# A change to a kernel

A Trainium2 kernel in raw Bass. Each change is traced through the code before it is run; then its result is given, and at the end why.

## The inputs

From the reference program:

~~~python
kernel_name = 'mk_recurrent_d2_jaxref_r8_ce2b8d'
~~~

The reference program's inputs, by name, type and shape:

~~~text
L0_attn_x: float32 [4, 1024, 256]
L0_attn_Wq: float32 [256, 256]
L0_attn_bq: float32 [256]
L0_attn_Bq: float32 [16, 256]
L0_attn_Aq: float32 [256, 16]
L0_attn_Wk: float32 [256, 256]
L0_attn_bk: float32 [256]
L0_attn_Bk: float32 [16, 256]
L0_attn_Ak: float32 [256, 16]
L0_attn_Wv: float32 [256, 256]
L0_attn_bv: float32 [256]
L0_attn_Bv: float32 [16, 256]
L0_attn_Av: float32 [256, 16]
L0_attn_Wo: float32 [256, 256]
L0_attn_bo: float32 [256]
L0_attn_Bo: float32 [16, 256]
L0_attn_Ao: float32 [256, 16]
L0_ffn_gate_w: float32 [32, 256]
L0_ffn_gate_bias: float32 [32]
L0_ffn_fc1_w: float32 [128, 256]
L0_ffn_fc2_w: float32 [256, 128]
L0_ffn_w1: float32 [32, 128, 128]
L0_ffn_w2: float32 [32, 128, 128]
L0_ffn_shared_up_w: float32 [512, 256]
L0_ffn_shared_down_w: float32 [256, 512]
L1_attn_Wq: float32 [2048, 256]
L1_attn_Wk: float32 [2048, 256]
L1_attn_Wv: float32 [2048, 256]
L1_attn_Wo: float32 [256, 2048]
L1_attn_bo: float32 [256]
L1_ffn_w1: float32 [704, 256]
L1_ffn_w2: float32 [704, 256]
L1_ffn_w3: float32 [256, 704]
~~~

## The kernel

This version passes the check below. Parts that the changes do not touch are left out, as marked.

~~~python
from contextlib import ExitStack
import numpy as np
import concourse.bass as bass
from concourse import mybir
F32 = mybir.dt.float32
FR = mybir.dt.float32r
BF16 = mybir.dt.bfloat16
ALU = mybir.AluOpType
ACT = mybir.ActivationFunctionType
AX = mybir.AxisListType
B, L, D = 4, 1024, 256
NTOK = B * L
CH = 512
NCH = NTOK // CH
E = 32
H0, D0 = 16, 16
H1, D1 = 32, 64
FF = 704
EPS = 1e-5
class Chain:
    def __init__(self, sem):
        self.sem, self.n, self.ops = sem, 0, []
    def __call__(self, fn, *waits, inc=True):
        self.ops.append((fn, waits, self.sem if inc else None, 1))
        self.n += inc
        return (self.sem, self.n)
    def dma(self, slot, out, in_, *waits):
        slot.n += 16
        self.ops.append((lambda e: e.dma_start(out, in_), waits, slot.sem, 16))
        return (slot.sem, slot.n)
    def wait(self, *waits):
        self.ops.append((None, waits, None, 0))
    def play(self, eng):
        met = {}
        def need(w):
            if w is None:
                return
            if isinstance(w, list):
                for x in w:
                    need(x)
                return
            sem, value = w
            if met.get(id(sem), 0) < value:
                eng.wait_ge(sem, value)
                met[id(sem)] = value
        for fn, waits, sem, by in self.ops:
            for w in waits:
                need(w)
            if fn is not None:
                ins = fn(eng)
                if sem is not None:
                    ins.then_inc(sem, by)
class Slot:
    def __init__(self, sem):
        self.sem, self.n = sem, 0
class Buf:
    def __init__(self, ap, slot=None):
        self.ap, self.slot, self.free, self.ready = ap, slot, [], []
class Ring:
    def __init__(self, bufs):
        self.bufs, self.at = bufs, 0
    def take(self):
        b = self.bufs[self.at % len(self.bufs)]
        self.at += 1
        return b
class Phase:
    def __init__(self, nc, name):
        self.nc, self.name, self.ctx = nc, name, ExitStack()
        self.count = 0
    def __enter__(self):
        self.ctx.__enter__()
        self.T, self.V, self.S, self.G, self.Q = (
            Chain(self.sem(f"q{x}")) for x in ("pe", "ve", "ac", "po", "sp"))
        return self
    def sem(self, name):
        return self.ctx.enter_context(self.nc.semaphore(f"{self.name}_{name}"))
    def slot(self):
        self.count += 1
        return Slot(self.sem(f"d{self.count}"))
    def sb(self, name, shape, dt=F32):
        return self.ctx.enter_context(self.nc.sbuf_tensor(f"{self.name}_{name}", shape, dt))
    def ring(self, name, n, shape, dt=F32, dma=False):
        return Ring([Buf(self.sb(f"{name}{i}", shape, dt), self.slot() if dma else None) for i in range(n)])
    def play(self):
        with self.nc.Block() as block:
            for on, chain in ((block.sync, self.Q), (block.gpsimd, self.G), (block.scalar, self.S),
                              (block.tensor, self.T), (block.vector, self.V)):
                on(chain.play)
    def __exit__(self, *a):
        return self.ctx.__exit__(*a)
def mm(out, lhsT, rhs, start, stop):
    return lambda e: e.matmul(out, lhsT, rhs, start=start, stop=stop)
def act(out, in_, func, **kw):
    return lambda e: e.activation(out, in_, func, **kw)
def tt(out, a, b, op):
    return lambda e: e.tensor_tensor(out, a, b, op)
def ts(out, a, s1, s2, op0, op1=None):
    if op1 is None:
        return lambda e: e.tensor_scalar(out, a, s1, s2, op0)
    return lambda e: e.tensor_scalar(out, a, s1, s2, op0, op1)
def stt(out, a, s, b, op0, op1):
    return lambda e: e.scalar_tensor_tensor(out=out, in0=a, scalar=s, in1=b, op0=op0, op1=op1)
def copy(out, in_):
    return lambda e: e.tensor_copy(out, in_)
def spread(ap, axis, n):
    x = ap.unsqueeze(axis)
    shape = list(x.shape)
    shape[axis] = n
    return x.broadcast_to(shape)
def tr(out, in_, ident):
    return lambda e: e.transpose(out, in_, ident)
def mm3(T, out, lh, ll, rh, rl, first, last, *waits):
    T(mm(out, lh, rh, first, False), *waits, inc=False)
    T(mm(out, lh, rl, False, False), inc=False)
    return T(mm(out, ll, rh, False, last), inc=last)
def split(P, n, h, l, src, *waits):
    a = P.V(copy(h, src), *waits)
    return P.V(tt(l, src, h.bitcast(F32), ALU.subtract), a)
def setup(nc, A, M):
    with Phase(nc, "s") as P:
        T, V, S, Q = P.T, P.V, P.S, P.Q
# ... lines 122 to 172 left out
def norm(P, M, xt, n, out, st, *waits):
    V, G = P.V, P.G
# ... lines 175 to 180 left out
        ms.append(V(lambda e, i=i: e.bn_aggr(mv[:, i, :], stats[:, i, :]), ms[i]))
    a = V(ts(var[:, 0:n], mv[:, 0:n, 1], EPS, None, ALU.add), ms)
    a = G(tt(rstd[:, 0:n], var[:, 0:n], M["half"][:, 0:n], ALU.pow), a)
    done = []
    for i in range(n):
        done.append(V(ts(out[:, i, :], xt[:, i, :], mv[:, i, 0:1], rstd[:, i:i + 1], ALU.subtract, ALU.mult), a))
    st.free = done
    return done
def first_half(nc, A, M, X):
    with Phase(nc, "f") as P:
        T, V, S, G, Q = P.T, P.V, P.S, P.G, P.Q
# ... lines 192 to 228 left out
        def load(c):
            b = xts.take()
            b.ready = [Q.dma(b.slot, b.ap[:, :, :], x_t[c], b.free)]
            return b
        loaded = {0: load(0)}
        def do_front(c):
# ... lines 235 to 328 left out
            C = lambda n: g["cc"][:, :, n]
            W = lambda n: g["wn"][:, :, n]
# ... lines 331 to 378 left out
            def up(e):
                pb = hb.take()
                m = mm3(T, pb.ap, M["w1_h"][:, e, :], M["w1_l"][:, e, :], lh.ap[:, :], ll.ap[:, :], True, True,
                        pb.free, lat)
                rl, sq = rls.take(), sqs.take()
                a = S(act(rl.ap[:, :], pb.ap, ACT.Relu), m, rl.free)
                pb.free = [a]
                a = S(act(sq.ap[:, :], rl.ap[:, :], ACT.Square), a, sq.free)
                rl.free = [a]
                sq.ready = [a]
                return sq, m
# ... lines 390 to 440 left out
def first_attention(nc, A, M, X):
    QP = (0, 0, 1, 1, 0, 2)
    KP = (0, 1, 0, 1, 2, 0)
    KS, KX = 96, 99
    with Phase(nc, "a") as P:
        T, V, S, G, Q = P.T, P.V, P.S, P.G, P.Q
# ... lines 447 to 450 left out
        turn = [1]
        def spare():
            return pv_[1 - turn[0]]
# ... lines 454 to 472 left out
        units = [(b, g) for b in range(B) for g in range(4)]
        vbuf = {}
        def load(u):
# ... lines 476 to 491 left out
            return q6, k6
        def maxima(q6, k6, half):
            mx, nm = mxs.take(), nms.take()
            got = []
            def piece(j, t, h):
                pb = sb_.take()
                m = T(mm(pb.ap, q6.ap[0:KS, half, j, t * 128:(t + 1) * 128], k6.ap[0:KS, j, h * CH:(h + 1) * CH],
                         True, True), q6.ready, k6.ready, pb.free)
                v = V(lambda e: e.tensor_reduce(mx.ap[:, j * 4 + t, h:h + 1], pb.ap, AX.X, ALU.max, negate=True),
                      m, mx.free)
                pb.free = [v]
                got.append(v)
            def both():
                v = V(tt(nm.ap[:, :], mx.ap[:, :, 0], mx.ap[:, :, 1], ALU.min), got, nm.free)
                mx.free = nm.ready = [v]
# ... lines 507 to 523 left out
            return [lambda j=j, t=t, h=h: piece(j, t, h) for j in range(4) for t in range(4)
                    for h in range(2)], both, rows
        def finish(b, half, oT, ready, place):
            out = []
            def load_x(t):
                xb = xbs.take()
                xb.ready = [Q.dma(xb.slot, xb.ap[:, :], A["x"][b * L + t * 128:b * L + (t + 1) * 128, :], xb.free)]
                return xb
# ... lines 532 to 546 left out
            def two(t):
                xb, av, v = hold[t]
                pb = place()
                for k in range(2):
                    m = T(tr(pb.ap[:, k * 128:(k + 1) * 128], av.ap[:, k * 128:(k + 1) * 128], ident[:, :]),
                          v, pb.free)
                av.free = [m]
                aT = aTs.take()
                a = S(act(aT.ap[:, :, :], pb.ap[:, 0:256].rearrange("p (k t) -> p k t", k=2), ACT.Copy), m, aT.free)
                pb.free = [a]
                hold[t] = [xb, aT, a]
# ... lines 558 to 577 left out
        bufs = [load(0), load(1)]
# ... lines 579 to 612 left out
        side = []
        oT, done = oTs.take(), [[], []]
# ... lines 615 to 651 left out
def gate_network(nc, A, M, X):
    with Phase(nc, "n") as P:
        T, V, S, G, Q = P.T, P.V, P.S, P.G, P.Q
        ps, ident = M["ps"], M["ident"]
        fq = [P.sb(f"fq{i}", [128, 2, 768], FR) for i in range(2)]
# ... lines 657 to 678 left out
        for i in range(3):
            w = raw[i][:, :, :].rearrange("p a b -> p (a b)")
            o = (fq[i] if i < 2 else f3)[:, :, :].rearrange("p a b -> p (a b)")
            n = V(ts(neg[i][:, :], w, thr[:, 1, i:i + 1], None, ALU.is_lt), b_)
            wq.append(V(stt(o, w, thr[:, 0, i:i + 1], neg[i][:, :], ALU.is_gt, ALU.subtract), n, a))
        misc = Ring([Buf(ps[:, i, :]) for i in (1, 2)])
        ab = Ring([Buf(ps[:, i, :]) for i in (3, 4, 5, 6)])
# ... lines 686 to 688 left out
        xns = P.ring("xn", 2, [128, 4, 256])
        xTh = P.ring("xTh", 2, [128, 2, CH], FR, dma=True)
        xTl = P.ring("xTl", 2, [128, 2, CH], FR, dma=True)
        sgs = P.ring("sg", 3, [128, CH])
        hds = P.ring("hd", 2, [128, 6, CH])
        gqs = P.ring("gq", 2, [128, 2, 256], dma=True)
        x1s = [P.slot() for _ in range(4)]
# ... lines 696 to 698 left out
        def do_front(c):
            xt = M["g"][:, 4 * c:4 * c + 4, :]
            xn, st = xns.take(), sts.take()
            ms = norm(P, M, xt, 4, xn.ap, st, xn.free)
            xh, xl = xTh.take(), xTl.take()
            xr, used = [], []
            for k in range(2):
                pb = misc.take()
                for i in range(4):
                    m = T(tr(pb.ap[:, i * 128:(i + 1) * 128], xn.ap[:, i, k * 128:(k + 1) * 128], ident[:, :]),
                          ms, pb.free)
                used.append(m)
                a = S(act(xh.ap[:, k, :], pb.ap, ACT.Copy), m, xh.free)
                v = V(tt(xl.ap[:, k, :], pb.ap, xh.ap[:, k, :].bitcast(F32), ALU.subtract), a, xl.free)
                pb.free = [v]
                xr += [a, v]
            xn.free = used
            for s, x in ((0, xh), (1, xl)):
                x.store = Q.dma(x.slot, X["xT"][s, :, :, c * CH:(c + 1) * CH].rearrange("k p t -> p k t"),
                                x.ap[:, :, :].bitcast(F32), xr)
                stores.append(x.store)
            front[c] = (xh, xl, xr)
        def do_body(c):
            xh, xl, xr = front.pop(c)
            hd = hds.take()
            hm = []
            for n in range(6):
                o = slice(n * 128, (n + 1) * 128)
                pa = []
                for f in range(2):
                    pb = ab.take()
                    for k in range(2):
                        T(mm(pb.ap, fq[f][:, k, o], xh.ap[:, k, :], k == 0, False), xr, wq, pb.free, inc=False)
                        m = T(mm(pb.ap, fq[f][:, k, o], xl.ap[:, k, :], False, k == 1), inc=k == 1)
                    pa.append((pb, m))
                sg = sgs.take()
                a = S(act(sg.ap[:, :], pa[0][0].ap, ACT.Sigmoid), pa[0][1], sg.free)
                pa[0][0].free = [a]
                v = V(tt(hd.ap[:, n, :], pa[1][0].ap, sg.ap[:, :], ALU.mult), a, pa[1][1], hd.free)
                pa[1][0].free = sg.free = [v]
                hm.append(v)
            xh.free, xl.free = [m, xh.store], [m, xl.store]
            return hd, hm
        def do_tail(c, hd, hm):
            for j in range(2):
                pb = fb.take()
                for i in range(2):
                    t = slice((2 * j + i) * 128, (2 * j + i + 1) * 128)
                    for n in range(6):
                        m = T(mm(pb.ap[:, i * 256:(i + 1) * 256], hd.ap[:, n, t], f3[:, n, :], n == 0, n == 5),
                              hm, pb.free)
                sg, gq = sgs.take(), gqs.take()
                a = S(act(sg.ap[:, :], pb.ap, ACT.Sigmoid), m, sg.free)
                v = V(tt(gq.ap[:, :, :].rearrange("p i d -> p (i d)"), pb.ap, sg.ap[:, :], ALU.mult), a, gq.free)
                pb.free = sg.free = [v]
                r = c * CH + j * 256
                gq.free = [Q.dma(gq.slot, X["g2"][r:r + 256, :].rearrange("(i p) d -> p i d", p=128),
                                 gq.ap[:, :, :], v)]
# ... lines 757 to 770 left out
def second_attention(nc, A, M, X, out):
    NP = H1 // 2
    NQ = L // 128
    with Phase(nc, "b") as P:
        T, V, S, G, Q = P.T, P.V, P.S, P.G, P.Q
        ps, ident = M["ps"], M["ident"]
        bank = [Buf(ps[:, i, :]) for i in range(8)]
        s_ = Ring(bank[0:3])
        pj = Ring(bank[3:5])
        t_ = Ring(bank[5:7])
        o_ = Ring(bank[7:8])
        cos, sin = P.sb("cos", [128, L]), P.sb("sin", [128, L])
        bob = P.sb("bob", [128, 256])
        maskf = P.sb("maskf", [128, 128])
        mask = P.sb("mask", [128, 128], BF16)
        identb = P.sb("identb", [128, 128], BF16)
        xThl = Ring([Buf((P.sb(f"xh{i}", [128, 2, L], FR), P.sb(f"xl{i}", [128, 2, L], FR)), P.slot())
                     for i in range(2)])
        raws = P.ring("raw", 2, [128, 2, 256], dma=True)
        whs = P.ring("wh", 2, [128, 2, 256], FR)
        wls = P.ring("wl", 2, [128, 2, 256], FR)
        vraws = P.ring("vraw", 1, [128, 2, 256], dma=True)
        vhs = P.ring("vh", 1, [128, 2, 256], FR)
        vls = P.ring("vl", 1, [128, 2, 256], FR)
        qfs = P.ring("qf", 2, [128, L])
        rts = P.ring("rt", 2, [128, L], dma=True)
        qps = P.ring("qp", 2, [128, L])
        kds = P.ring("kd", 2, [128, 2, L])
        vvs = P.ring("vv", 2, [128, NQ, 256])
        pps = P.ring("pp", 5, [128, 2, 256])
        pts = P.ring("pt", 5, [128, 4, 128])
        gps = P.ring("gp", 4, [128, L])
        oT = P.sb("oT", [128, NP // 2, L])
        oT_free = [[[], []] for _ in range(NP // 2)]
        wos = P.ring("wo", 1, [128, NP // 2, 256], dma=True)
        sac = P.sb("sac", [128, NQ, 256])
        nms = P.ring("nm", 8, [128, 2])
# ... lines 808 to 813 left out
        c0 = P.slot()
        Q.dma(c0, cos[:, :], A["cos"])
        Q.dma(c0, sin[:, :], A["sin"])
        Q.dma(c0, maskf[:, :], A["mask"])
        mc = Q.dma(c0, bob[:, :], A["bo1"].partition_broadcast(128))
        mk = [V(copy(mask[:, :], maskf[:, :]), mc), V(copy(identb[:, :], ident[:, :]))]
        for b in kds.bufs:
            b.ready = [V(lambda e, b=b: e.memset(b.ap[0:64, 1, :], 0.0)),
                       V(lambda e, b=b: e.memset(b.ap[64:128, 0, :], 0.0))]
        for b in pps.bufs:
            b.ready = [G(lambda e, b=b: e.memset(b.ap[:, :, 0:64], 0.0))]
        stores = []
        w_qk = {n: A[f"W1{n}T"].rearrange("(c p) o -> p c o", p=128) for n in "qkv"}
        wo_t = A["W1oT"].rearrange("(n p) o -> p n o", p=128)
        def load_x(b):
            x = xThl.take()
            for s in range(2):
                x.ready = [Q.dma(x.slot, x.ap[s][:, :, :].bitcast(F32),
                                 X["xT"][s, :, :, b * L:(b + 1) * L].rearrange("k p t -> p k t"), x.free)]
            return x
        def load_w(p, with_v):
            r = raws.take()
            Q.dma(r.slot, r.ap[:, :, 0:128], w_qk["q"][:, :, p * 128:(p + 1) * 128], r.free)
            m = Q.dma(r.slot, r.ap[:, :, 128:256], w_qk["k"][:, :, p * 128:(p + 1) * 128], r.free)
            h, l = whs.take(), wls.take()
            a = G(ts(r.ap[:, :, 0:128], r.ap[:, :, 0:128], 0.125, 1.0, ALU.mult, ALU.mult), m)
            a = G(ts(h.ap[:, :, :], r.ap[:, :, :], 1.0, 1.0, ALU.mult, ALU.mult), a, h.free)
            a2 = G(tt(l.ap[:, :, :], r.ap[:, :, :], h.ap[:, :, :].bitcast(F32), ALU.subtract), a, l.free)
            r.free = [a2]
            h.ready = l.ready = [a, a2]
            vw = None
            if with_v:
                r = vraws.take()
                m = Q.dma(r.slot, r.ap[:, :, :], w_qk["v"][:, :, p * 128:(p + 2) * 128], r.free)
                vh, vl = vhs.take(), vls.take()
                a = G(ts(vh.ap[:, :, :], r.ap[:, :, :], 1.0, 1.0, ALU.mult, ALU.mult), m, vh.free)
                a2 = G(tt(vl.ap[:, :, :], r.ap[:, :, :], vh.ap[:, :, :].bitcast(F32), ALU.subtract), a, vl.free)
                r.free = [a2]
                vh.ready = [a, a2]
                vw = (vh, vl)
            return h, l, vw
        def project(x, w, p, res):
            h, l, vw = w
            xh, xl = x.ap
            out = []
            def qk(n, f, half):
                pb = pj.take()
                o = slice(n * 128, (n + 1) * 128)
                t = slice(half * CH, (half + 1) * CH)
                for k in range(2):
                    m = mm3(T, pb.ap, h.ap[:, k, o], l.ap[:, k, o], xh[:, k, t], xl[:, k, t], k == 0, k == 1,
                            x.ready, h.ready, pb.free)
                a = S(act(f.ap[:, t], pb.ap, ACT.Copy), m, f.free)
                pb.free = [a]
                f.got.append(a)
                h.free = l.free = x.used = [m]
            def turn(f):
                rt = rts.take()
                for i in range(4):
                    j = i ^ 1
                    rt.ready = [Q.dma(rt.slot, rt.ap[32 * i:32 * i + 32, :], f.ap[32 * j:32 * j + 32, :],
                                      f.got, rt.free)]
                f.rt = rt
            def rope(n, f):
                rt = f.rt
                g = G(tt(rt.ap[:, :], rt.ap[:, :], sin[:, :], ALU.mult), rt.ready)
                v = V(tt(f.ap[:, :], f.ap[:, :], cos[:, :], ALU.mult), rt.ready, mc)
                f.add = [g, v]
            def add(n, f):
                rt = f.rt
                if n == 0:
                    q = qps.take()
                    m = [V(tt(q.ap[:, :], f.ap[:, :], rt.ap[:, :], ALU.add), f.add, q.free)]
                    q.ready = m
                    res["q"] = q
                else:
                    kd = kds.take()
                    m = [V(tt(kd.ap[64 * i:64 * i + 64, i, :], f.ap[64 * i:64 * i + 64, :],
                              rt.ap[64 * i:64 * i + 64, :], ALU.add), f.add, kd.free) for i in range(2)]
                    kd.ready = kd.ready[-2:] + m if len(kd.ready) == 2 else kd.ready[:2] + m
                    res["k"] = kd
                f.free = rt.free = m
            def values(j):
                if j == 0:
                    res["vv"] = vvs.take()
                    res["vv"].ready = []
                vv = res["vv"]
                vh, vl = vw
                pb = pj.take()
                for i in range(2):
                    t = slice((2 * j + i) * 128, (2 * j + i + 1) * 128)
                    for k in range(2):
                        m = mm3(T, pb.ap[:, i * 256:(i + 1) * 256], xh[:, k, t], xl[:, k, t], vh.ap[:, k, :],
                                vl.ap[:, k, :], k == 0, k == 1, x.ready, vh.ready, pb.free)
                a = S(act(vv.ap[:, 2 * j:2 * j + 2, :].rearrange("p i d -> p (i d)"), pb.ap, ACT.Copy), m, vv.free)
                pb.free = [a]
                vv.ready.append(a)
                vh.free = vl.free = x.used = [m]
            fq, fk = qfs.take(), qfs.take()
            fq.got, fk.got = [], []
            out.append([lambda: qk(0, fq, 0)])
            out.append([lambda: qk(0, fq, 1), lambda: turn(fq)])
            out.append([lambda: qk(1, fk, 0)])
            out.append([lambda: qk(1, fk, 1), lambda: turn(fk), lambda: rope(0, fq)])
            out.append([lambda: add(0, fq)])
            out.append([lambda: rope(1, fk)])
            out.append([lambda: add(1, fk)])
            out.append([])
            if vw:
                for j in range(4):
                    out[4 + j].append(lambda j=j: values(j))
            return out
        class Unit:
            pass
        def local_unit(b, p, i, res):
            u = Unit()
            q, kd, vv = res["q"], res["k"], res["vv"]
            lo = max(0, 128 * i - 64)
            n = 128 * (i + 1) - lo
            half = p % 2
            chunks = [c for c in (0, 1) if i + c > 0]
            def first():
                pb = s_.take()
                sc = pb.ap[:, 0:2 * n].rearrange("p (h k) -> p h k", h=2)
                T(mm(sc, q.ap[:, i * 128:(i + 1) * 128], kd.ap[:, :, lo:lo + n], True, False),
                  q.ready, kd.ready, pb.free, inc=False)
                m = T(mm(sc[:, :, n - 128:n], identb[:, :], spread(mask[:, :], 1, 2), False, True), mk)
                q.free = kd.free = [m]
                nm, sm = nms.take(), sms.take()
                v = V(lambda e: e.tensor_reduce(nm.ap[:, :], sc, AX.X, ALU.max, negate=True), m, nm.free)
                u.pp = pp = pps.take()
                es = [S(act(pp.ap[:, h, 256 - n:256], sc[:, h, :], ACT.Exp, bias=nm.ap[:, h:h + 1],
                            accum_out=sm.ap[:, h:h + 1]), v, pp.free, sm.free, pp.ready) for h in range(2)]
                pb.free = nm.free = es
                u.es, u.sm = es, sm
            def second():
                rc, sm, pp = rcs.take(), u.sm, u.pp
                v = V(lambda e: e.reciprocal(rc.ap[:, :], sm.ap[:, :]), u.es, rc.free)
                sm.free = [v]
                u.norm = [G(ts(pp.ap[:, h, 256 - n:256], pp.ap[:, h, 256 - n:256], rc.ap[:, h:h + 1], 1.0,
                               ALU.mult, ALU.mult), v) for h in range(2)]
                rc.free = u.norm
            def third():
                pp = u.pp
                pb = t_.take()
                for h in range(2):
                    for c in chunks:
                        at = (2 * c + h) * 128
                        m = T(tr(pb.ap[:, at:at + 128], pp.ap[:, h, c * 128:(c + 1) * 128], ident[:, :]),
                              u.norm, pp.ready, pb.free)
                pp.free = [m]
                u.pt = pt = pts.take()
                at = 256 * chunks[0]
                v = V(copy(pt.ap[:, :, :].rearrange("p a b -> p (a b)")[:, at:512], pb.ap[:, at:512]), m, pt.free)
                pb.free = [v]
                pt.ready = [v]
            def fourth():
                if i % 4 == 0:
                    u.o = local_unit.o = o_.take()
                po = local_unit.o
                for c in chunks:
                    for h in range(2):
                        m = T(mm(po.ap[64 * h:64 * h + 64, (i % 4) * 128:(i % 4 + 1) * 128],
                                 vv.ap[:, i - 1 + c, half * 128 + 64 * h:half * 128 + 64 * h + 64],
                                 u.pt.ap[:, 2 * c + h, :], c == chunks[0], c == 1),
                              u.pt.ready, vv.ready, po.free)
                u.pt.free = [m]
                if i == NQ - 1:
                    vv.free = [m]
                if i % 4 == 3:
                    evac(p, i // 4, po, m)
            u.stages = (first, second, third, fourth)
            return u
        def evac(p, half, po, m):
            sl = p % (NP // 2)
            a = S(act(oT[:, sl, half * CH:(half + 1) * CH], po.ap, ACT.Copy), m, oT_free[sl][half])
            po.free = [a]
            oT_ready[half].append(a)
        def global_unit(b, p, i, h, res):
            u = Unit()
            q, kd, vv = res["q"], res["k"], res["vv"]
            n = 128 * (i + 1)
            def first():
                x = 2 * (global_unit.turn % 2)
                global_unit.turn += 1
                nb = (n + 511) // 512
                bs = bank[x:x + nb]
                sc = ps[:, x:x + 2, :].rearrange("p a b -> p (a b)")
                free = [f for bb in bs for f in bb.free]
                for w in range(nb):
                    e = min(n, 512 * (w + 1))
                    m = T(mm(sc[:, 512 * w:e], q.ap[:, i * 128:(i + 1) * 128], kd.ap[:, h, 512 * w:e], True,
                             w < nb - 1), q.ready, kd.ready, free)
                m = T(mm(sc[:, n - 128:n], identb[:, :], mask[:, :], False, True), mk)
                q.free = kd.free = [m]
                nm, sm = nms.take(), sms.take()
                v = V(lambda e: e.tensor_reduce(nm.ap[:, 0:1], sc[:, 0:n], AX.X, ALU.max, negate=True), m, nm.free)
                u.pp = pp = gps.take()
                es = [S(act(pp.ap[:, 0:n], sc[:, 0:n], ACT.Exp, bias=nm.ap[:, 0:1], accum_out=sm.ap[:, 0:1]),
                        v, pp.free, sm.free)]
                for bb in bs:
                    bb.free = es
                nm.free = es
                u.es, u.sm = es, sm
            def second():
                rc, sm, pp = rcs.take(), u.sm, u.pp
                v = V(lambda e: e.reciprocal(rc.ap[:, 0:1], sm.ap[:, 0:1]), u.es, rc.free)
                sm.free = [v]
                u.norm = [G(ts(pp.ap[:, 0:n], pp.ap[:, 0:n], rc.ap[:, 0:1], 1.0, ALU.mult, ALU.mult), v)]
                rc.free = u.norm
            def third():
                pp = u.pp
                u.pt = []
                for w in range(0, i + 1, 4):
                    pb = t_.take()
                    e = min(i + 1, w + 4)
                    for c in range(w, e):
                        m = T(tr(pb.ap[:, (c - w) * 128:(c - w + 1) * 128], pp.ap[:, c * 128:(c + 1) * 128],
                                 ident[:, :]), u.norm, pb.free)
                    pt = pts.take()
                    u.pt.append(pt)
                    v = V(copy(pt.ap[:, 0:e - w, :].rearrange("p a b -> p (a b)"), pb.ap[:, 0:(e - w) * 128]), m,
                          pt.free)
                    pb.free = [v]
                    pt.ready = [v]
                pp.free = [m]
            def fourth():
                if i % 4 == 0 and h == 0:
                    local_unit.o = o_.take()
                po = local_unit.o
                for c in range(i + 1):
                    at = (p % 2) * 128 + 64 * h
                    m = T(mm(po.ap[64 * h:64 * h + 64, (i % 4) * 128:(i % 4 + 1) * 128],
                             vv.ap[:, c, at:at + 64], u.pt[c // 4].ap[:, c % 4, :], c == 0, c == i),
                          u.pt[c // 4].ready, vv.ready, po.free)
                    u.pt[c // 4].free = [m]
                if i == NQ - 1 and h == 1:
                    vv.free = [m]
                if i % 4 == 3 and h == 1:
                    evac(p, i // 4, po, m)
            u.stages = (first, second, third, fourth)
            return u
        global_unit.turn = 0
        oT_ready = [[], []]
        def outputs(b, half):
            wo = wos.take()
            wo.ready = [Q.dma(wo.slot, wo.ap[:, :, :], wo_t[:, half * 8:half * 8 + 8, :], wo.free)]
            def piece(t):
                if half:
                    gx = gxs.take()
                    r = slice(b * L + t * 128, b * L + (t + 1) * 128)
                    Q.dma(gx.slot, gx.ap[:, 0, :], X["g2"][r, :], gx.free)
                    gm = Q.dma(gx.slot, gx.ap[:, 1, :], X["x1"][r, :], gx.free)
                pb = pj.take()
                ready = oT_ready[t // 4][-NP // 2:]
                for n in range(8):
                    m = T(mm(pb.ap[:, 0:256], oT[:, n, t * 128:(t + 1) * 128], wo.ap[:, n, :], n == 0, n == 7),
                          ready, wo.ready, pb.free)
                for n in range(8):
                    oT_free[n][t // 4] = [m]
                wo.free = [m]
                if not half:
                    v = V(tt(sac[:, t, :], pb.ap[:, 0:256], bob[:, :], ALU.add), m, mc, sac_free.get(t))
                    pb.free = [v]
                    sac_ready[t] = v
                    return
                s1, s2, fo = s1s.take(), s2s.take(), fos.take()
                v = V(tt(s1.ap[:, :], pb.ap[:, 0:256], sac[:, t, :], ALU.add), m, sac_ready[t], s1.free)
                pb.free = [v]
                sac_free[t] = v
                v = V(tt(s2.ap[:, :], s1.ap[:, :], gx.ap[:, 0, :], ALU.mult), v, gm, s2.free)
                s1.free = [v]
                v = V(tt(fo.ap[:, :], s2.ap[:, :], gx.ap[:, 1, :], ALU.add), v, fo.free)
                s2.free = gx.free = [v]
                fo.free = [Q.dma(fo.slot, out_d[r, :], fo.ap[:, :], v)]
                stores.append(fo.free[0])
            return [[lambda t=t: piece(t)] for t in range(8)]
        out_d = out
        sac_ready, sac_free = {}, {}
        turns = [(b, p) for b in range(B) for p in range(NP)]
        x = load_x(0)
        xnext = load_x(1)
        w = load_w(0, True)
        res = {}
        for piece in project(x, w, 0, res):
            for f in piece:
                f()
        w = load_w(1, False)
        pipe = []
        side = []
        def step(unit, more):
            if unit is not None:
                unit.stages[0]()
            pipe.insert(0, unit)
            for f in more:
                f()
            for at, stage in ((1, 1), (3, 2), (4, 3)):
                if len(pipe) > at and pipe[at] is not None:
                    pipe[at].stages[stage]()
            del pipe[5:]
        for n, (b, p) in enumerate(turns):
            if p < NP - 1:
                units = [local_unit(b, p, i, res) for i in range(NQ)]
            else:
                units = [global_unit(b, p, i, h, res) for i in range(NQ) for h in range(2)]
            nxt = None
            if n + 1 < len(turns):
                b2, p2 = turns[n + 1]
                if p2 == 0:
                    x = xnext
                nxt = dict(res)
                work = project(x, w, p2, nxt)
                if n + 2 < len(turns):
                    w = load_w(turns[n + 2][1], turns[n + 2][1] % 2 == 0)
            else:
                work = [[] for _ in range(8)]
            for i, unit in enumerate(units):
                more = work[i] if i < 8 else []
                if i < 8 and side:
                    more = more + side.pop(0)
                if i == len(units) - 1 and i < 7:
                    more = more + [f for z in work[i + 1:] for f in z]
                step(unit, more)
            if p in (NP // 2 - 1, NP - 1):
                side = outputs(b, p // (NP // 2))
                if n + 1 == len(turns):
                    for z in side:
                        step(None, z)
            if nxt is not None and turns[n + 1][1] == 0:
                if b + 2 < B:
                    prev_x = xThl.bufs[b % 2]
                    prev_x.free = list(prev_x.used)
                    xnext = load_x(b + 2)
            if nxt is not None:
                res = nxt
        Q.wait(*stores)
        P.play()
def build(nc, A, out):
    X = {
        "qk": nc.dram_tensor("qk_parts", [2, 3, 256, NTOK], BF16).ap(),
        "v": nc.dram_tensor("v_rows", [NTOK, H0 * 32], F32).ap(),
        "xT": nc.dram_tensor("xT_parts", [2, 2, 128, NTOK], F32).ap(),
        "x1": nc.dram_tensor("x1_rows", [NTOK, D], F32).ap(),
        "g2": nc.dram_tensor("g2_rows", [NTOK, D], F32).ap(),
    }
    with ExitStack() as ctx:
        def sb(name, shape, dt=F32):
            return ctx.enter_context(nc.sbuf_tensor(name, shape, dt))
        M = {
            "ps": ctx.enter_context(nc.psum_tensor("ps", [128, 8, 512], F32)),
            "ident": sb("ident", [128, 128]),
            "half": sb("half", [128, 8]),
        }
        with ExitStack() as c0:
            M["g"] = c0.enter_context(nc.sbuf_tensor("g", [128, 32, 256], F32))
            M["wo"] = c0.enter_context(nc.sbuf_tensor("wo", [128, 2, 256], F32))
            M["bob"] = c0.enter_context(nc.sbuf_tensor("bob", [128, 256], F32))
            with ExitStack() as c1:
                def sb1(name, shape, dt=F32):
                    return c1.enter_context(nc.sbuf_tensor(name, shape, dt))
                for n in "hl":
                    M[f"wqkv_{n}"] = sb1(f"wqkv_{n}", [128, 2, 768], FR)
                    M[f"wf_{n}"] = sb1(f"wf_{n}", [128, 2, 128], FR)
                    M[f"wg_{n}"] = sb1(f"wg_{n}", [128, 2, 128], FR)
                    M[f"ws_{n}"] = sb1(f"ws_{n}", [128, 2, 512], FR)
                    M[f"w1_{n}"] = sb1(f"w1_{n}", [128, E, 128], FR)
                M["w2"] = sb1("w2", [128, E, 128])
                M["sdn"] = sb1("sdn", [128, 4, 256])
                M["fc2"] = sb1("fc2", [128, 256])
                M["bvb"] = sb1("bvb", [128, 256])
                M["gbb"] = sb1("gbb", [128, E])
                M["bqk"] = sb1("bqk", [128, 2, 2])
                setup(nc, A, M)
                first_half(nc, A, M, X)
            if STOP == 1:
                return dump(nc, M, out)
            first_attention(nc, A, M, X)
            if STOP == 2:
                return dump(nc, M, out)
            gate_network(nc, A, M, X)
        second_attention(nc, A, M, X, out)
def tail_only(nc, A, out):
    X = {
        "xT": nc.dram_tensor("xT_parts", [2, 2, 128, NTOK], F32).ap(),
        "x1": nc.dram_tensor("x1_rows", [NTOK, D], F32).ap(),
        "g2": nc.dram_tensor("g2_rows", [NTOK, D], F32).ap(),
    }
    with ExitStack() as ctx:
        M = {
            "ps": ctx.enter_context(nc.psum_tensor("ps", [128, 8, 512], F32)),
            "ident": ctx.enter_context(nc.sbuf_tensor("ident", [128, 128], F32)),
            "half": ctx.enter_context(nc.sbuf_tensor("half", [128, 8], F32)),
        }
        with ExitStack() as c0:
            M["g"] = c0.enter_context(nc.sbuf_tensor("g", [128, 32, 256], F32))
            with Phase(nc, "y") as P:
                sl = P.slot()
                P.V(lambda e: e.memset(M["half"][:, :], -0.5))
                P.Q.dma(sl, M["ident"][:, :], A["ident"])
                P.Q.wait(P.Q.dma(sl, M["g"][:, :, :], A["x1in"].rearrange("(n p) d -> p n d", p=128)))
# ... lines 1214 to 1216 left out
def dump(nc, M, out):
    with Phase(nc, "z") as P:
        sl = P.slot()
        P.Q.wait(P.Q.dma(sl, out.rearrange("(n p) d -> p n d", p=128), M["g"][:, :, :]))
        P.play()
STOP = 0
def layout(inputs):
    def t(a):
        return np.ascontiguousarray(np.asarray(a).T)
    f = {k: np.asarray(v) for k, v in inputs.items()}
    out = {"x": np.ascontiguousarray(f["L0_attn_x"].reshape(NTOK, D))}
    for x in "qkvo":
# ... lines 1229 to 1231 left out
        out[f"b{x}"] = f[f"L0_attn_b{x}"]
    for x in "qk":
        out[f"b{x}"] = t(out[f"b{x}"].reshape(2, 128))
    out["gateT"] = t(f["L0_ffn_gate_w"])
# ... lines 1236 to 1250 left out
    ang = (np.arange(L, dtype=np.float32)[None, :] * inv[:, None]).astype(np.float32)
    cos, sin = np.cos(ang), np.sin(ang)
    out["cos"] = np.ascontiguousarray(np.concatenate([cos] * 4, 0), dtype=np.float32)
    out["sin"] = np.ascontiguousarray(np.concatenate([-sin, sin] * 2, 0), dtype=np.float32)
    q, k = np.arange(128)[:, None], np.arange(128)[None, :]
    out["mask"] = np.ascontiguousarray(np.where(q >= k, 0.0, -3e38), dtype=np.float32)
    return out
def kernel(**inputs):
    from concourse import bacc
    from concourse.bass_utils import run_bass_kernel_spmd
    nc = bacc.Bacc("TRN2", target_bir_lowering=False, num_devices=1)
    arrays, A = {}, {}
    for name, a in layout(inputs).items():
        arrays[f"in_{name}"] = a
        A[name] = nc.dram_tensor(f"in_{name}", a.shape, mybir.dt.from_np(a.dtype), kind="ExternalInput").ap()
    out = nc.dram_tensor("out_0", (NTOK, D), F32, kind="ExternalOutput").ap()
    build(nc, A, out)
    r = run_bass_kernel_spmd(nc, [arrays], core_ids=[0])
    return r.results[0]["out_0"].reshape(B, L, D)
~~~

## The check

Each version is built for the chip and then run in the instruction-level simulator with its race detector on. The run must end, and the outputs must be finite and agree with the reference within bounds. A version can fail by a data race, a semaphore race, a deadlock, NaN or inf, wrong values, a read of memory that it has not written, or a refusal by the build. The simulator fills memory that was never written with NaN and refuses most reads of bytes that still belong to an earlier tile.

## Change 1, to the kernel above

~~~diff
--- before.py
+++ after.py
@@ -793,7 +793,9 @@
         vhs = P.ring("vh", 1, [128, 2, 256], FR)
         vls = P.ring("vl", 1, [128, 2, 256], FR)
         qfs = P.ring("qf", 2, [128, L])
-        rts = P.ring("rt", 2, [128, L], dma=True)
+        rts = P.ring("rt", 2, [128, L])
+        for r in rts.bufs:
+            r.slots = [P.slot(), P.slot()]
         qps = P.ring("qp", 2, [128, L])
         kds = P.ring("kd", 2, [128, 2, L])
         vvs = P.ring("vv", 2, [128, NQ, 256])
@@ -817,9 +819,10 @@
         Q.dma(c0, maskf[:, :], A["mask"])
         mc = Q.dma(c0, bob[:, :], A["bo1"].partition_broadcast(128))
         mk = [V(copy(mask[:, :], maskf[:, :]), mc), V(copy(identb[:, :], ident[:, :]))]
+        kz = []
         for b in kds.bufs:
-            b.ready = [V(lambda e, b=b: e.memset(b.ap[0:64, 1, :], 0.0)),
-                       V(lambda e, b=b: e.memset(b.ap[64:128, 0, :], 0.0))]
+            kz += [V(lambda e, b=b: e.memset(b.ap[0:64, 1, :], 0.0)),
+                   V(lambda e, b=b: e.memset(b.ap[64:128, 0, :], 0.0))]
         for b in pps.bufs:
             b.ready = [G(lambda e, b=b: e.memset(b.ap[:, :, 0:64], 0.0))]
         stores = []
@@ -831,31 +834,40 @@
                 x.ready = [Q.dma(x.slot, x.ap[s][:, :, :].bitcast(F32),
                                  X["xT"][s, :, :, b * L:(b + 1) * L].rearrange("k p t -> p k t"), x.free)]
             return x
-        def load_w(p, with_v):
+        def load_w(p):
             r = raws.take()
             Q.dma(r.slot, r.ap[:, :, 0:128], w_qk["q"][:, :, p * 128:(p + 1) * 128], r.free)
             m = Q.dma(r.slot, r.ap[:, :, 128:256], w_qk["k"][:, :, p * 128:(p + 1) * 128], r.free)
-            h, l = whs.take(), wls.take()
-            a = G(ts(r.ap[:, :, 0:128], r.ap[:, :, 0:128], 0.125, 1.0, ALU.mult, ALU.mult), m)
-            a = G(ts(h.ap[:, :, :], r.ap[:, :, :], 1.0, 1.0, ALU.mult, ALU.mult), a, h.free)
-            a2 = G(tt(l.ap[:, :, :], r.ap[:, :, :], h.ap[:, :, :].bitcast(F32), ALU.subtract), a, l.free)
-            r.free = [a2]
-            h.ready = l.ready = [a, a2]
-            vw = None
-            if with_v:
-                r = vraws.take()
-                m = Q.dma(r.slot, r.ap[:, :, :], w_qk["v"][:, :, p * 128:(p + 2) * 128], r.free)
-                vh, vl = vhs.take(), vls.take()
-                a = G(ts(vh.ap[:, :, :], r.ap[:, :, :], 1.0, 1.0, ALU.mult, ALU.mult), m, vh.free)
-                a2 = G(tt(vl.ap[:, :, :], r.ap[:, :, :], vh.ap[:, :, :].bitcast(F32), ALU.subtract), a, vl.free)
-                r.free = [a2]
-                vh.ready = [a, a2]
-                vw = (vh, vl)
-            return h, l, vw
-        def project(x, w, p, res):
-            h, l, vw = w
+            return split_w(r, whs.take(), wls.take(), m)
+        def load_v(p):
+            r = vraws.take()
+            m = Q.dma(r.slot, r.ap[:, :, :], w_qk["v"][:, :, p * 128:(p + 2) * 128], r.free)
+            return split_w(r, vhs.take(), vls.take(), m)
+        def split_w(r, h, l, m):
+            h.ready = []
+            r.free = []
+            def high():
+                h.ready.append(S(act(h.ap[:, :, :], r.ap[:, :, :], ACT.Copy), m, h.free))
+            def low(k):
+                a = G(tt(l.ap[:, k, :], r.ap[:, k, :], h.ap[:, k, :].bitcast(F32), ALU.subtract), h.ready[0], l.free)
+                r.free.append(a)
+                h.ready.append(a)
+            return h, l, [high, lambda: low(0), lambda: low(1)]
+        def values(x, vw, vv, j):
+            vh, vl = vw
             xh, xl = x.ap
-            out = []
+            pb = pj.take()
+            t = slice(j * 128, (j + 1) * 128)
+            for k in range(2):
+                m = mm3(T, pb.ap[:, 0:256], xh[:, k, t], xl[:, k, t], vh.ap[:, k, :], vl.ap[:, k, :],
+                        k == 0, k == 1, x.ready, vh.ready, pb.free)
+            a = S(act(vv.ap[:, j, :], pb.ap[:, 0:256], ACT.Copy), m, vv.free)
+            pb.free = [a]
+            vv.ready.append(a)
+            vh.free = vl.free = x.used = [m]
+        def project(x, w, res):
+            h, l = w
+            xh, xl = x.ap
             def qk(n, f, half):
                 pb = pj.take()
                 o = slice(n * 128, (n + 1) * 128)
@@ -863,66 +875,53 @@
                 for k in range(2):
                     m = mm3(T, pb.ap, h.ap[:, k, o], l.ap[:, k, o], xh[:, k, t], xl[:, k, t], k == 0, k == 1,
                             x.ready, h.ready, pb.free)
-                a = S(act(f.ap[:, t], pb.ap, ACT.Copy), m, f.free)
+                a = S(act(f.ap[:, t], pb.ap, ACT.Copy, scale=1.0 if n else 0.125), m, f.free)
                 pb.free = [a]
-                f.got.append(a)
                 h.free = l.free = x.used = [m]
-            def turn(f):
-                rt = rts.take()
+                rt = f.rt
                 for i in range(4):
                     j = i ^ 1
-                    rt.ready = [Q.dma(rt.slot, rt.ap[32 * i:32 * i + 32, :], f.ap[32 * j:32 * j + 32, :],
-                                      f.got, rt.free)]
-                f.rt = rt
-            def rope(n, f):
+                    rt.got[half] = Q.dma(rt.slots[half], rt.ap[32 * i:32 * i + 32, t], f.ap[32 * j:32 * j + 32, t],
+                                         a, rt.free)
+            def rope(n, f, half):
                 rt = f.rt
-                g = G(tt(rt.ap[:, :], rt.ap[:, :], sin[:, :], ALU.mult), rt.ready)
-                v = V(tt(f.ap[:, :], f.ap[:, :], cos[:, :], ALU.mult), rt.ready, mc)
-                f.add = [g, v]
-            def add(n, f):
+                t = slice(half * CH, (half + 1) * CH)
+                g = G(tt(rt.ap[:, t], rt.ap[:, t], sin[:, t], ALU.mult), rt.got[half], mc)
+                v = V(tt(f.ap[:, t], f.ap[:, t], cos[:, t], ALU.mult), rt.got[half], mc)
+                f.add[half] = [g, v]
+            def add(n, f, half):
                 rt = f.rt
+                t = slice(half * CH, (half + 1) * CH)
                 if n == 0:
-                    q = qps.take()
-                    m = [V(tt(q.ap[:, :], f.ap[:, :], rt.ap[:, :], ALU.add), f.add, q.free)]
-                    q.ready = m
-                    res["q"] = q
+                    if half == 0:
+                        res["q"] = qps.take()
+                        res["q"].ready = []
+                    q = res["q"]
+                    m = [V(tt(q.ap[:, t], f.ap[:, t], rt.ap[:, t], ALU.add), f.add[half], q.free)]
+                    q.ready += m
                 else:
-                    kd = kds.take()
-                    m = [V(tt(kd.ap[64 * i:64 * i + 64, i, :], f.ap[64 * i:64 * i + 64, :],
-                              rt.ap[64 * i:64 * i + 64, :], ALU.add), f.add, kd.free) for i in range(2)]
-                    kd.ready = kd.ready[-2:] + m if len(kd.ready) == 2 else kd.ready[:2] + m
-                    res["k"] = kd
-                f.free = rt.free = m
-            def values(j):
-                if j == 0:
-                    res["vv"] = vvs.take()
-                    res["vv"].ready = []
-                vv = res["vv"]
-                vh, vl = vw
-                pb = pj.take()
-                for i in range(2):
-                    t = slice((2 * j + i) * 128, (2 * j + i + 1) * 128)
-                    for k in range(2):
-                        m = mm3(T, pb.ap[:, i * 256:(i + 1) * 256], xh[:, k, t], xl[:, k, t], vh.ap[:, k, :],
-                                vl.ap[:, k, :], k == 0, k == 1, x.ready, vh.ready, pb.free)
-                a = S(act(vv.ap[:, 2 * j:2 * j + 2, :].rearrange("p i d -> p (i d)"), pb.ap, ACT.Copy), m, vv.free)
-                pb.free = [a]
-                vv.ready.append(a)
-                vh.free = vl.free = x.used = [m]
+                    if half == 0:
+                        res["k"] = kds.take()
+                        res["k"].ready = []
+                    kd = res["k"]
+                    m = [V(tt(kd.ap[64 * i:64 * i + 64, i, t], f.ap[64 * i:64 * i + 64, t],
+                              rt.ap[64 * i:64 * i + 64, t], ALU.add), f.add[half], kd.free) for i in range(2)]
+                    kd.ready += m
+                f.done += m
+                if half:
+                    f.free = rt.free = f.done
             fq, fk = qfs.take(), qfs.take()
-            fq.got, fk.got = [], []
-            out.append([lambda: qk(0, fq, 0)])
-            out.append([lambda: qk(0, fq, 1), lambda: turn(fq)])
-            out.append([lambda: qk(1, fk, 0)])
-            out.append([lambda: qk(1, fk, 1), lambda: turn(fk), lambda: rope(0, fq)])
-            out.append([lambda: add(0, fq)])
-            out.append([lambda: rope(1, fk)])
-            out.append([lambda: add(1, fk)])
-            out.append([])
-            if vw:
-                for j in range(4):
-                    out[4 + j].append(lambda j=j: values(j))
-            return out
+            for f in (fq, fk):
+                f.rt, f.add, f.done = rts.take(), [None, None], []
+                f.rt.got = [None, None]
+            return [[lambda: qk(0, fq, 0)],
+                    [lambda: qk(0, fq, 1)],
+                    [lambda: rope(0, fq, 0), lambda: qk(1, fk, 0)],
+                    [lambda: add(0, fq, 0), lambda: rope(0, fq, 1), lambda: qk(1, fk, 1)],
+                    [lambda: add(0, fq, 1), lambda: rope(1, fk, 0)],
+                    [lambda: add(1, fk, 0), lambda: rope(1, fk, 1)],
+                    [lambda: add(1, fk, 1)],
+                    []]
         class Unit:
             pass
         def local_unit(b, p, i, res):
@@ -936,7 +935,7 @@
                 pb = s_.take()
                 sc = pb.ap[:, 0:2 * n].rearrange("p (h k) -> p h k", h=2)
                 T(mm(sc, q.ap[:, i * 128:(i + 1) * 128], kd.ap[:, :, lo:lo + n], True, False),
-                  q.ready, kd.ready, pb.free, inc=False)
+                  q.ready, kd.ready, kz, pb.free, inc=False)
                 m = T(mm(sc[:, :, n - 128:n], identb[:, :], spread(mask[:, :], 1, 2), False, True), mk)
                 q.free = kd.free = [m]
                 nm, sm = nms.take(), sms.take()
@@ -1003,7 +1002,7 @@
                 for w in range(nb):
                     e = min(n, 512 * (w + 1))
                     m = T(mm(sc[:, 512 * w:e], q.ap[:, i * 128:(i + 1) * 128], kd.ap[:, h, 512 * w:e], True,
-                             w < nb - 1), q.ready, kd.ready, free)
+                             w < nb - 1), q.ready, kd.ready, kz, free)
                 m = T(mm(sc[:, n - 128:n], identb[:, :], mask[:, :], False, True), mk)
                 q.free = kd.free = [m]
                 nm, sm = nms.take(), sms.take()
@@ -1091,14 +1090,23 @@
         out_d = out
         sac_ready, sac_free = {}, {}
         turns = [(b, p) for b in range(B) for p in range(NP)]
+        vw = load_v(0)
+        w = load_w(0)
         x = load_x(0)
         xnext = load_x(1)
-        w = load_w(0, True)
-        res = {}
-        for piece in project(x, w, 0, res):
-            for f in piece:
+        for f in vw[2] + w[2]:
+            f()
+        res = {"vv": vvs.take()}
+        res["vv"].ready = []
+        work = project(x, w[:2], res)
+        for i in range(8):
+            for f in work[i]:
                 f()
-        w = load_w(1, False)
+            values(x, vw[:2], res["vv"], i)
+        w = load_w(1)
+        for f in w[2]:
+            f()
+        vw = load_v(2)
         pipe = []
         side = []
         def step(unit, more):
@@ -1117,22 +1125,33 @@
             else:
                 units = [global_unit(b, p, i, h, res) for i in range(NQ) for h in range(2)]
             nxt = None
+            work = [[] for _ in range(8)]
             if n + 1 < len(turns):
-                b2, p2 = turns[n + 1]
-                if p2 == 0:
+                if turns[n + 1][1] == 0:
                     x = xnext
                 nxt = dict(res)
-                work = project(x, w, p2, nxt)
+                work = project(x, w[:2], nxt)
                 if n + 2 < len(turns):
-                    w = load_w(turns[n + 2][1], turns[n + 2][1] % 2 == 0)
-            else:
-                work = [[] for _ in range(8)]
+                    w = load_w(turns[n + 2][1])
+                    work[6] += w[2][0:2]
+                    work[7] += w[2][2:3]
+                if p % 2 == 0 and n + 2 < len(turns):
+                    vn = vvs.take()
+                    vn.ready = []
+                    vx = xnext if p == NP - 2 else x
+                    work[0] += vw[2][0:2]
+                    work[1] += vw[2][2:3]
+                if n // 2 * 2 + 2 < len(turns):
+                    for i in range(4):
+                        work[4 + i].append(lambda i=i, vn=vn, vx=vx, vw=vw: values(vx, vw[:2], vn, p % 2 * 4 + i))
+                if p % 2:
+                    nxt["vv"] = vn
+            if len(units) > 8:
+                work = [work[i // 2] if i % 2 == 0 else [] for i in range(16)]
             for i, unit in enumerate(units):
-                more = work[i] if i < 8 else []
-                if i < 8 and side:
-                    more = more + side.pop(0)
-                if i == len(units) - 1 and i < 7:
-                    more = more + [f for z in work[i + 1:] for f in z]
+                more = list(work[i])
+                if side:
+                    more += side.pop(0)
                 step(unit, more)
             if p in (NP // 2 - 1, NP - 1):
                 side = outputs(b, p // (NP // 2))
@@ -1146,6 +1165,8 @@
                     xnext = load_x(b + 2)
             if nxt is not None:
                 res = nxt
+                if p % 2 and n + 3 < len(turns):
+                    vw = load_v(turns[n + 3][1])
         Q.wait(*stores)
         P.play()
 def build(nc, A, out):
~~~

### Trace

1. The hunks, in diff order.
 - `rts`: each buffer's single DMA slot goes. Each of the 2 buffers gets `r.slots = [P.slot(), P.slot()]`, two more semaphores in total.
 - `kds`: the memset tokens move from `b.ready` to a shared list `kz`.
 - `load_w`/`load_v`/`split_w`: the high part moves to the Scalar queue and the low part stays on GpSimd in two pieces. `h.ready` and `r.free` become lists that are appended to.
 - `values(x, vw, vv, j)`: one 128-token block per call, a `pj` bank with columns 0:256, and an append to `vv.ready`.
 - `project`: scale 0.125 at evacuation, and half-wise DMA, rope and add.
 - `local_unit` and `global_unit`: `kz` added to the score waits.
 - Prologue: new load order, `res = {"vv": vvs.take()}`, and `values` called 8 times.
 - Main loop: `vn = vvs.take(); vn.ready = []` at even `p`, values spread over two turns, work spread over 16 units at p=15, and `load_v` at the end of odd turns.

2. `rts` semaphores. Each half issues 4 DMAs on `rt.slots[half]`, and `rt.got[half]` keeps the last token: 64 on first use, 128 on the second. The next four wait on `rt.free = f.done`, whose adds follow the wait for the full 64. The full count covers all four DMAs, so an early +1 from one of them cannot satisfy the wait. Over 64 projections the value reaches 4096. This closes.

3. In-place rope. Does `f.ap[:, t] *= cos` overwrite bytes a DMA still reads? V waits for `rt.got[half]`, all four DMAs of that half; the other half has disjoint columns. `f.got` is gone, but each DMA waits on `a`, the Copy that wrote the same columns. The sin multiply now also waits on `mc`. Closed by `rt.got[half], mc`.

4. Zero halves of `kd`. V memsets partitions 0:64 of plane 1 and 64:128 of plane 0; the adds write the opposite quarters. Scores wait on `kd.ready` and `kz`, so both writers are covered.

5. Weight rings. Turn 0 projects with buffer 1 and calls `load_w(2)` on buffer 0. `high` runs at `work[6]` with `h.free` from the last `qk` on buffer 0, after `m` of the DMA. `low(k)` waits `h.ready[0]`, which exists because `high` ran first. `low(1)` is at `work[7]`, before the next turn's `qk` at step 0. On 16-unit turns these fall on units 12 and 14, still in time. The new operands are an SBUF ACT copy to float32r and GpSimd reads of SBUF only, which touch no PSUM.

6. Which lists change after being handed to a queue? `Chain.__call__` stores `waits` by reference, and `play` walks them only at the end: `for x in w: need(x)`. A list appended to after a call therefore adds later tokens to an earlier instruction. `h.ready`: every append for a given list precedes the `mm3` calls that take it, and the reset makes a new list. `r.free`: the old list is complete before the next load. `q.ready` and `kd.ready`: resets happen at steps 3 and 5, while that buffer's last `first()` was at the last step of the previous turn. Those four are fine.

7. `vv.ready`, by hand. `vvs` has 2 buffers. The prologue takes buffer 0 (turns 0 and 1). At turn 0, `vn` is buffer 1 (turns 2 and 3). At turn 2, p=2 is even, so `vn = vvs.take()` returns index 2 % 2 = buffer 0, and `vn.ready = []` runs before any step of turn 2.

8. Is buffer 0 still in use at that moment? `step` inserts at position 0 and runs stage 3 (`fourth`) at position 4. Turn 1's unit 7 enters at step 7 of turn 1, so its `fourth` runs at step 3 of turn 2. Units 4, 5 and 6 run theirs at steps 0, 1 and 2. All four captured `vv = res["vv"]`, the buffer 0 object.

9. What do those calls store? `u.pt.ready, vv.ready, po.free` reads the attribute at call time, so it stores the new list, empty at that point. Does the same list grow? `work[4 + i]` of turn 2 and of turn 3 call `values(vx, vw[:2], vn, ...)` with `vn` = buffer 0, and `vv.ready.append(a)` changes that list in place. It ends with 8 Scalar tokens, four from turn 2 and four from turn 3.

10. At `play`, the tensor queue reaches the `fourth` of turn 1's unit 4 (turn 2, step 0) and emits waits up to the Scalar token of `values(..., 7)` at turn 3, step 7. `met` cannot skip them, since the values exceed any reached. That Scalar copy waits on `m`, a matmul later on the same tensor queue. The tensor engine is in order for matmuls and stands at the semaphore wait, so the matmul never issues. Scalar never reaches the count. The cycle is tensor → scalar → tensor.

11. Was the old code exposed to the same late append? It reset the list inside `values(0)`, placed in `out[4]`. Step 4 of a turn comes after step 3, the last pending `fourth`. The change moved the reset to the start of the turn and so opened the gap. The stale-token reading would have been harmless had the list stayed empty; the appends make it a blocking wait.

12. Remaining places. At n=14, `vx = xnext` and `vw` is `load_v(0)` from the end of n=13, the right batch and pair. n=62 takes no `vn`, and its guard 64 < 64 adds no values. The `vh` overwrite is at step 0 of the even turn after its last `values`, with `vh.free` set. For `pj`, each `values` or `qk` frees its bank with its Scalar copy. No race or unwritten read appears before turn 2. The omitted lines of other phases are unchanged.

13. Weighing. The cycle in steps 7 to 10 does not depend on timing: every schedule reaches the wait at the start of turn 2 and stops there. Nothing earlier was found to fail, and nothing added is refused by the rules at hand. The forecast is a hang in the second attention phase, with the tensor queue waiting for Scalar evacuations of value projections queued behind it.

Verdict before the run: it deadlocks (chance of passing: 3 in 100).

### Result

The version deadlocked.

~~~text
DeadlockException: Deadlock detected!
simulate(): machine quiescent with 31 timeline(s) still parked — deadlock:
  core 0 I-23199: parked on SemWait { wait: SyncWait { sync_type: semaphore, id: 167, ant_name: Some("b_qac"), wait_mode: sem_ge_imm, wait_value: Some(76), wait_reg: None }, receive_overhead_ns: 0 }
  core 0 I-25356: parked on SemWait { wait: SyncWait { sync_type: semaphore, id: 166, ant_name: Some("b_qve"), wait_mode: sem_ge_imm, wait_value: Some(85), wait_reg: None }, receive_overhead_ns: 35 }
  core 0 I-27826: parked on SemWait { wait: SyncWait { sync_type: semaphore, id: 166, ant_name: Some("b_qve"), wait_mode: sem_ge_imm, wait_value: Some(84), wait_reg: None }, receive_overhead_ns: 8 }
[cut]
~~~

## Trying a fix

Steps 7 to 11 found it. By count, `b_qac` 76 is turn 2's second `qk` copy, and `b_qve` 84 and 85 are step 1's maximum and reciprocal: all sit behind step 0's `fourth`. The tensor wait itself is cut. The reset belongs in `values` at `j == 0`.

~~~diff
--- before.py
+++ after.py
@@ -857,4 +857,6 @@
             vh, vl = vw
             xh, xl = x.ap
+            if j == 0:
+                vv.ready = []
             pb = pj.take()
             t = slice(j * 128, (j + 1) * 128)
@@ -1138,5 +1140,4 @@
                 if p % 2 == 0 and n + 2 < len(turns):
                     vn = vvs.take()
-                    vn.ready = []
                     vx = xnext if p == NP - 2 else x
                     work[0] += vw[2][0:2]
~~~

Block 0 always runs at step 4 of an eight-unit even turn, after the old buffer's last `fourth` at step 3. Earlier calls therefore keep the completed old list, and the new list holds all eight copies before its first reader. `vv.free` is then also current. No buffer or semaphore is added. The remaining risk is a fault from turn 2 onward that the hang hid; the other reused lists look sound. Chance of passing: 88 in 100.

The patched version passed the check.

The run confirms the cure in the simulator; the patched version was not run on a chip. The program's waits change, and the value projections stay spread over two turns, so nothing is given up and no order beyond need is added. "Block 0 always runs at step 4 of an eight-unit even turn" is false once: the prologue also calls `values` with block 0, before any `fourth` exists. Its own reset of `res["vv"].ready` is now redundant, not a fault.

## Why change 1 failed

The deciding rule comes from the code: a wait list stored by reference must gain no token of work that itself needs the instruction that stored it, here through matmuls queued behind it. Before the change, a whole turn lay between a buffer's last `fourth` and its reset. The patched version leaves one step, fixed by the pipeline depth and by `work[4 + i]`. The cycle was in the emitted semaphore waits, so a chip would hang too (not run).

The trace in hindsight. The forecast was right, and by the real cause: steps 7 to 10 decided it. Step 11 is false in "The change moved the reset to the start of the turn and so opened the gap": the change moved it to the start of the turn before, and with the old schedule, which ran every `values` call for that buffer in turn 3, a reset at the start of turn 3 would still have been safe. Its sentence on step 4 and step 3 is true, but was not the margin that protected the old code. In the passing kernel buffer 0 was reset inside `values(0)` at step 4 of turn 3, while its last `fourth` ran at step 3 of turn 2; the `fourth` stages pending in turn 3 use buffer 1. The ring indices of step 7 and the 8 tokens of step 9 hold on recounting. The patched version leaves the `rts`, `kz` and weight-split changes alone and passes, which settles those doubts for the simulator. No deciding step rested on left-out lines. The counts given with the fix take it that lines 808 to 813, which are left out, queue nothing on the Scalar or Vector engine.

To carry over. When a change moves a ring buffer's take and list reset earlier in a pipelined kernel, list the delayed stages that still read that attribute. If waits are stored by reference, check whether the list they capture grows afterwards with tokens of later work.
